# A change to a kernel

A Trainium2 kernel in raw Bass. Each change is traced through the code before it is run; then its result is given, and at the end why.

## The inputs

From the reference program:

~~~python
kernel_name = 'mk_sandwich_d1_jaxref_r8_afa092'
_drawn_inputs = setup_inputs
def setup_inputs(seed: int=0):
    np.random.seed(seed)
    _w = jnp.asarray
    def _L0_attn_setup():
        import jax, jax.numpy as jnp
        import numpy as np
        B, S, E, H = (4, 512, 128, 16)
        D = E // H
        def _phi(x):
            return jax.nn.elu(x) + 1.0
        key = jax.random.key(seed)
        k1, k2, k3 = jax.random.split(key, 3)
        x = jax.random.normal(k1, (B, S, E), dtype=jnp.float32)
        W_qkv = jax.random.normal(k2, (E, 3 * E), dtype=jnp.float32) * E ** (-0.5)
        b_qkv = jnp.zeros((3 * E,), dtype=jnp.float32)
        W_proj = jax.random.normal(k3, (E, E), dtype=jnp.float32) * E ** (-0.5)
        b_proj = jnp.zeros((E,), dtype=jnp.float32)
        return {'x': x, 'W_qkv': W_qkv, 'b_qkv': b_qkv, 'W_proj': W_proj, 'b_proj': b_proj}
    _L0_attn_in = _L0_attn_setup()
    def _L0_ffn_setup():
        import jax, jax.numpy as jnp
        import numpy as np
        EPS = 1e-05
        LN_EPS = 1e-05
        NUM_EXPERTS = 8
        TOP_K = 2
        HIDDEN = 128
        INTER = 256
        def _swiglu(x, wg, wu, wd):
            return jax.nn.silu(x @ wg) * (x @ wu) @ wd
        key = jax.random.key(seed)
        ks = jax.random.split(key, 10)
        B, S, H, I, E = (8, 512, HIDDEN, INTER, NUM_EXPERTS)
        std_h = 1.0 / np.sqrt(H)
        std_i = 1.0 / np.sqrt(I)
        return {'x': jax.random.normal(ks[0], (B, S, H), dtype=jnp.float32), 'ln_scale': jnp.ones((H,), dtype=jnp.float32), 'ln_bias': jnp.zeros((H,), dtype=jnp.float32), 'gate_w': jax.random.normal(ks[1], (E, H), dtype=jnp.float32) * 0.01, 'Wg': jax.random.normal(ks[2], (E, H, I), dtype=jnp.float32) * std_h, 'Wu': jax.random.normal(ks[3], (E, H, I), dtype=jnp.float32) * std_h, 'Wd': jax.random.normal(ks[4], (E, I, H), dtype=jnp.float32) * std_i, 'sWg': jax.random.normal(ks[5], (H, I), dtype=jnp.float32) * std_h, 'sWu': jax.random.normal(ks[6], (H, I), dtype=jnp.float32) * std_h, 'sWd': jax.random.normal(ks[7], (I, H), dtype=jnp.float32) * std_i}
    _L0_ffn_in = _L0_ffn_setup()
    _d = {'L0_attn_x': _L0_attn_in['x'], 'L0_attn_W_qkv': _L0_attn_in['W_qkv'], 'L0_attn_b_qkv': _L0_attn_in['b_qkv'], 'L0_attn_W_proj': _L0_attn_in['W_proj'], 'L0_attn_b_proj': _L0_attn_in['b_proj'], 'L0_ffn_ln_scale': _L0_ffn_in['ln_scale'], 'L0_ffn_ln_bias': _L0_ffn_in['ln_bias'], 'L0_ffn_gate_w': _L0_ffn_in['gate_w'], 'L0_ffn_Wg': _L0_ffn_in['Wg'], 'L0_ffn_Wu': _L0_ffn_in['Wu'], 'L0_ffn_Wd': _L0_ffn_in['Wd'], 'L0_ffn_sWg': _L0_ffn_in['sWg'], 'L0_ffn_sWu': _L0_ffn_in['sWu'], 'L0_ffn_sWd': _L0_ffn_in['sWd']}
    _x0 = _d['L0_attn_x']
    _d['L0_attn_x'] = jax.random.normal(jax.random.fold_in(jax.random.key(seed), 1), (8, 1024, 128), dtype=_x0.dtype)
    del _x0
    return _d
def setup_inputs(seed=0):
    import zlib
    import numpy as np
    out = dict(_drawn_inputs(seed))
    spreads = {'L0_attn_b_qkv': (0.0, 0.1),
     'L0_attn_b_proj': (0.0, 0.1),
     'L0_ffn_ln_scale': (1.0, 0.2),
     'L0_ffn_ln_bias': (0.0, 0.1)}
    factors = {}
    for name, (base, spread) in spreads.items():
        noise = np.random.default_rng([zlib.crc32(name.encode()), seed]).standard_normal(out[name].shape)
        drawn = base * np.exp(spread * noise) if base else spread * noise
        out[name] = jnp.asarray(drawn.astype(out[name].dtype))
    for name, factor in factors.items():
        out[name] = (out[name] * factor).astype(out[name].dtype)
    return out
~~~

## The kernel

This version passes the check below. Parts that the changes do not touch are left out, as marked.

~~~python
import concourse.bass as bass
from concourse import mybir
from contextlib import ExitStack
import functools
import itertools
import math
P = 128
E = 128
B, S = 8, 1024
NT = S // P
HEADS, D = 16, 8
INTER = 256
IC = INTER // P
NE = 8
TOK = B * S
W = 2 * P
CAP = TOK + W
ROW = E + 16
QU = 8
HALF = QU // 2
YB = 4
MIX = 4
LISTS = 6
N1 = LISTS * QU
N2 = 24
TABLE = N1 + N2
UNITS = TABLE - 1
HALVES = TABLE // HALF
GROUPS = TABLE // QU
SLOTS = NE * CAP + NE * W
PADS = 2 * (NE * W + NE * W)
TILES = 2
WSLOTS = 4
RING = 4
X_AHEAD = 3
BORDER_ROWS = {N1 - 3: (), N1 - 2: (N1,), N1 - 1: (N1 + 1,), N1: (N1 + 2, N1 + 3)}
BORDER_PACK = N1 - 2
DOWN_AFTER = 2
SLOTS_C = 4
LANES = 4
SEG = 3 * NE
ORDER = ("e", "e", "e", "s", "s", "e", "e", "s", "s", "e", "e", "e")
L_ORDER = ("e", "e", "e", "e", "s", "s", "s", "s", "e", "e", "e", "e")
PER_STEP = len(ORDER)
PLAIN_STEP = B + 1
# ... lines 46 to 54 stand in the diff
L_X1_OF_SLOT = {7: range(0, 2), 8: range(2, 4), 9: range(4, 6), 10: range(6, 7), 11: range(7, 8)}
# ... lines 56 to 62 stand in the diff
WARM = 10
COLUMNS_AT = 2
FILL_FIRST = 15
FILL_LAST = 7
PHI_NEXT_AT = (20, 23)
PHI_1_AT = (5, 9, 13, 16, 20)
THIRD = 0.375
X_STATS_AT = (16, 17, 18, 19, 21, 22, 24, 25)
PHI_AT = (15, 17, 20, 23, 25, 26, 29)
WEIGHTS_AT = (17, 19, 22, 23, 24, 25, 27)
ROUTER_AT = tuple(range(43, 59))
PRODUCTS_AT = (40, 47, 58, 66)
SLOTS_AT = (59, 60, 61, 62)
TABLE_AT = tuple(range(1, 36))
RANK_AT = 4
PACK_AT = 5
HEAD = ("d", "x", "k", "k", "d", "x", "k", "k")
MIX_AHEAD = 2
SUMS_SLOT = 1
ATTN_SLOT = (2, 2, 3, 3)
U_SLOT = (2, 3)
L_U_SLOT = (4, 4)
L_LOGITS_SLOT = 4
LOGITS_SLOT = 3
RANK_SLOT = 9
XN_SLOT = 10
Q_SLOT = 11
U_OF_SLOT = 1
L_U_OF_SLOT = 4
XN_OF_SLOT = {3: range(0, 1), 4: range(1, 3), 5: range(3, 4), 6: range(4, 6), 7: range(6, 7), 8: range(7, 8)}
FIRST_XNORM = 4
STAGES = 7
ROWS_AT = (4, 5)
LAST_ROWS_AT = (2, 4)
C_LOAD_AT = (58, 59, 60, 62, 63)
# ... lines 98 to 105 stand in the diff
EXP_SLOT = {B - 1: PER_STEP - 2, B: 5}
E_WEIGHTS_AT = (81, 82, 83, 84, 85)
L_WEIGHTS_AT = (68, 69, 70, 71, 81)
Y_EVERY = 4
LAST_ROWS_FROM = PLAIN_UNIT - 1
Y_BEHIND = 3
XNT_AT = 6
Q_AT = 6
XN_TILES = {1: range(0, 4), 2: range(4, 6), 4: range(6, 8)}
EXP_AT = 5
M_SPINE = 90
M_PHI_AT = (0, 1, 5, 8, 13, 18, 25)
M_X_STATS_AT = (41, 43, 45, 47, 49, 51, 52, 54, 56)
M_WEIGHTS_AT = (2, 3, 4, 6, 7, 9)
M_TAILS_AT = (10, 11, 12, 14, 15, 16, 17, 19, 20)
M_HIDDEN_AT = (25, 33, 38, 48, 53, 58, 62, 66, 70, 76, 80, 86)
M_TABLE_AT = tuple(range(21, 63))
M_ROUTER_AT = tuple(range(54, 71))
M_SLOTS_AT = (78, 79, 81, 82, 83)
L_SPINE = 124
L_HIDDEN_AT = (8, 13, 19, 25, 59, 66, 74, 82, 92, 102, 112, 122)
L_TABLE_AT = tuple(range(33, 48)) + tuple(range(83, 118))
L_ROUTER_AT = tuple(range(50, 67))
L_SLOTS_AT = (75, 76, 77, 78, 79)
P_STRAND = 6
KEEP = 2 * NT * E + NT
def program(nc, x, w_qkv, b_qkv, w_proj, b_proj, ln_scale, ln_bias, gate_w, wg, wu, wd, swg, swu, swd, out):
    f32, f32r, bf16, i32 = mybir.dt.float32, mybir.dt.float32r, mybir.dt.bfloat16, mybir.dt.int32
    ALU, ACT, AX = mybir.AluOpType, mybir.ActivationFunctionType, mybir.AxisListType
    ds = bass.ds
    x_v = x.rearrange("b (p t) f -> b p (t f)", t=NT)
    out_v = out.rearrange("b (p t) f -> b p (t f)", t=NT)
    wgu_dram = nc.dram_tensor("wgu_dram", (NE, P, 2 * INTER), f32, kind="Internal").ap()
    slots_dram = nc.dram_tensor("slots_dram", (SLOTS, ROW), f32, kind="Internal").ap()
    routed_dram = nc.dram_tensor("routed_dram", (2 * TOK + PADS, E), f32, kind="Internal").ap()
    routed_v = routed_dram[0:2 * TOK, :].rearrange("(b p t) f -> b p (t f)", b=B, p=P)
    ctx = ExitStack()
    with ctx:
        def sb(name, shape, dt=f32):
            return ctx.enter_context(nc.sbuf_tensor(name, shape, dt))
        def pb(name):
            return ctx.enter_context(nc.psum_tensor(name, [P, 512], f32))
        def sem(name):
            return ctx.enter_context(nc.semaphore(name))
        wqkv = sb("wqkv", [P, 3 * E])
        wgu = [sb("wgu_slots", [P, NE, 2 * INTER]), sb("pair_rows", [P, NE, 2 * INTER])]
        wdn = sb("wdn", [P, NE, IC * E])
        swgu = sb("swgu", [P, 2 * INTER])
        swdn = sb("swdn", [P, IC * E])
        means = sb("means", [P, IC * (NE + 1)])
# ... lines 156 to 198 left out
        sum_a, gap_a, mean_a = (sb(f"{i}_a", [P, NT]) for i in ("sum", "gap", "mean"))
        sum_r, gap_r, mean_r, var_r = (sb(f"{i}_r", [P, 2 * NT]) for i in ("sum", "gap", "mean", "var"))
# ... lines 201 to 243 left out
        to = sb("to", [P, SEG])
# ... lines 245 to 270 left out
        sq, r_t = sb("sq", [P, B, NT]), sb("r_t", [P, B - SUMMED, NT])
        r_c = sb("r_c", [P, len(C_GROUPS), 2 * NT])
        bank_t = [pb("bank_t0"), pb("bank_t1")]
        bank_p = [pb("bank_p0"), pb("bank_p1")]
        bank_g = [pb("bank_g0"), pb("bank_g1")]
        bank_h = [pb("bank_h0"), pb("bank_h1")]
        ring = [bank_g[0], bank_h[0], bank_g[1], bank_h[1]]
        gate_banks, up_banks = [bank_g[0], bank_p[0]], [bank_h[0], bank_p[1]]
        row_banks, y_banks = [bank_g[1], bank_t[0]], [bank_h[1], bank_t[1]]
        alone_row_banks, alone_y_banks = [bank_g[1], bank_p[0]], [bank_h[1], bank_p[1]]
# ... lines 281 to 301 left out
        sq_ready, tail_ps, sq_done = sem("sq_ready"), sem("tail_ps"), sem("sq_done")
# ... lines 303 to 307 left out
        dve_passed, pool_passed = sem("dve_passed"), sem("pool_passed")
        att_sb, pq_sb, pk_sb, kvm_sb = sem("att_sb"), sem("pq_sb"), sem("pk_sb"), sem("kvm_sb")
        x1_done = sem("x1_done")
        r_ready, oh_ready, slots_ready = sem("r_ready"), sem("oh_ready"), sem("slots_ready")
        hid_sb, yi_sb = sem("hid_sb"), sem("yi_sb")
        shid_sb = sem("shid_sb")
        pads_ready, table_ready = sem("pads_ready"), sem("table_ready")
        res_ready = sem("res_ready")
        lane_out = [sem("lane_out0"), sem("lane_out1"), sem("lane_out2"), sem("lane_out3")]
        pads_in = sem("pads_in")
        xb_in = [sem(f"xb_in{i}") for i in range(QU)]
        y_out = [[sem(f"y_out{i}_{t}") for t in range(TILES)] for i in range(YB)]
        stored = sem("stored")
        minus_set = sem("minus_set")
        pair_in = [sem(f"pair_in{i}") for i in range(SLOTS_C)]
        last_in = [sem(f"last_in{i}") for i in range(QUARTERS)]
        pair_sum, pair_read = sem("pair_sum"), sem("pair_read")
        def of(b, n, k=0):
            return b * n + k
        def is_int(b):
            return isinstance(b, int)
        def w_unit(i):
            return wgu[0][:, i % WSLOTS, :]
        def pair(b):
            places = [work[:, 1 + 2 * i:3 + 2 * i, :].rearrange("p a n -> p (a n)") for i in range(2)]
            places += [pad_rows[:, :, :].rearrange("p e n -> p (e n)")[:, 0:2 * NT * E], u_rows_[:, :, :, :].rearrange("p a t n -> p (a t n)")[:, 0:2 * NT * E]]
            return places[b % SLOTS_C].rearrange("p (t c n) -> p t c n", c=2, n=E)
        def kept(b, a, z):
            return keep[:, ds(b, 1), a:z].rearrange("p b n -> p (b n)")
        def u_bank(i):
            return bank_t[1 - i]
        def gate_bank(k):
            return gate_banks[k % 2 if k >= PLAIN else 0]
        def up_bank(k):
            return up_banks[k % 2 if k >= PLAIN else 0]
        def row_bank(n):
            if n < ALONE_UNIT:
                return row_banks[0]
            return (row_banks if n >= PLAIN_UNIT else alone_row_banks)[n % 2]
        def y_bank(n):
            if n < ALONE_UNIT - DOWN_AFTER:
                return y_banks[0]
            return (y_banks if n >= PLAIN_UNIT else alone_y_banks)[n % 2]
        def sy_bank(m, half):
            return alone_y_banks[half] if m == B - 1 else y_banks[0]
        def kv_bank(f, i):
            return (bank_g[0], bank_h[0], bank_p[0], bank_p[1])[i] if f >= MIX else bank_p[i % 2]
        def down_block(i):
            if i < IC:
                return swdn[:, i * E:(i + 1) * E]
# ... lines 358 to 364 stand in the diff
        def order(j):
            return ORDER if j + MIX < B else L_ORDER
        def slot_of(n):
            if n >= PLAIN_UNIT:
                return PLAIN + n - PLAIN_UNIT
            j, i = divmod(n, QU)
            return j * PER_STEP + [at for at, what in enumerate(order(j)) if what == "e"][i]
        def slots_of(step):
            j, shared, unit = step - MIX, 0, (step - MIX) * QU
            for i, what in enumerate(order(j) if step < PLAIN_STEP else ("e",) * QU):
                k = j * PER_STEP + i
                if what == "e":
                    yield k, unit, None
                    unit += 1
                else:
                    yield k, None, (shared // 2, shared % 2)
                    shared += 1
        def rows_before(n):
            return BORDER_ROWS.get(n, range(n + X_AHEAD, min(n + X_AHEAD + 1, UNITS)))
        def own_ring(m):
            return 0 <= m < MIX - 1
        def has(b):
            return 0 <= b < B
        block = ctx.enter_context(nc.Block())
        @block.sync
        def _(sp):
            def load_x(b):
                if b >= 2:
                    sp.wait_ge(x_loaded[b % 2], 16 * (b // 2))
                sp.dma_start(kept(b, 0, NT * E), x_v[b, :, :]).then_inc(x_loaded[b % 2], 16)
            load_x(0)
            sp.dma_start(wqkv[:, :], w_qkv).then_inc(qkv_loaded, 16)
            sp.dma_start(bias_row[:, :], b_qkv.rearrange("(a n) -> a n", a=1)).then_inc(qkv_loaded, 16)
            sp.dma_start(gate_t[:, :], gate_w.rearrange("e f -> f e"), allow_slow_non_contiguous=True).then_inc(w_loaded, 16)
            sp.dma_start(ln_sc[:, :], ln_scale.rearrange("(f a) -> f a", a=1)).then_inc(w_loaded, 16)
            sp.dma_start(ln_bi[:, :], ln_bias.rearrange("(f a) -> f a", a=1)).then_inc(w_loaded, 16)
            load_x(1)
            sp.dma_start(swgu[:, 0:INTER], swg).then_inc(sw_loaded, 16)
            sp.dma_start(swgu[:, INTER:2 * INTER], swu).then_inc(sw_loaded, 16)
            sp.dma_start(swdn[:, :].rearrange("p (c n) -> p c n", c=IC), swd.rearrange("(c p) n -> p c n", p=P)).then_inc(sw_loaded, 16)
            load_x(2)
            load_x(3)
            for h in range(2):
                e = slice(h * NE // 2, (h + 1) * NE // 2)
                stage = gu_stage[:, h, :].rearrange("p (e n) -> p e n", e=NE // 2)
                sp.dma_start(stage[:, :, 0:INTER], wg[e, :, :].rearrange("e p n -> p e n")).then_inc(ew_loaded, 16)
                sp.dma_start(stage[:, :, INTER:2 * INTER], wu[e, :, :].rearrange("e p n -> p e n")).then_inc(ew_loaded, 16)
            for e in range(NE):
                sp.dma_start(wdn[:, e, :].rearrange("p (c n) -> p c n", c=IC), wd[e, :, :].rearrange("(c p) n -> p c n", p=P)).then_inc(ew_loaded, 16)
            sp.wait_ge(ew_loaded, 16 * (4 + NE))
# ... lines 415 to 448 left out
                for q in range(QUARTERS):
                    at = slice(q * width, (q + 1) * width)
                    sp.dma_start(pair(B - 1).rearrange("p t c n -> p (t c n)")[:, at], routed_v[B - 1, :, at]).then_inc(last_in[q], 16)
            def store(b, i):
                sp.wait_ge(res_ready, i + 1)
                sp.dma_start(out_v[b, :, :], kept(b, 0, NT * E)).then_inc(stored, 16)
            def store_last():
                mid = NT // 2 * E
                for i, (a, z) in enumerate(((0, mid), (mid, 2 * mid))):
                    sp.wait_ge(res_ready, B + i)
                    sp.dma_start(out_v[B - 1, :, a:z], kept(B - 1, a, z)).then_inc(stored, 16)
            def rows_landed(batches):
                for lane in lane_out:
                    sp.wait_ge(lane, 16 * (2 * NT // LANES) * batches)
            def y_landed(units):
                for place in range(YB):
                    for done in y_out[place]:
                        sp.wait_ge(done, 16 * len([n for n in range(units) if n // HALF % YB == place]))
            sp.wait_ge(table_ready, 1)
            sp.wait_ge(w_out, 32)
            for n in range(WSLOTS):
                load_weights(n)
            rows_landed(2)
            for n in range(QU):
                load_unit(n)
            for n in range(UNITS - WSLOTS):
                j, i = divmod(n, QU)
                sp.wait_ge(up_ps, slot_of(n) + 1)
                if i == QU - WSLOTS and j < LISTS:
                    sp.wait_ge(table_ready, j + 2)
                load_weights(n + WSLOTS)
                if n in PADS_AT:
                    share = NE // len(PADS_AT)
                    load_pads(range(PADS_AT.index(n) * share, PADS_AT.index(n) * share + share))
                for half in range(2):
                    if j < LISTS and i == (ROWS_AT if j < LISTS - 1 else LAST_ROWS_AT)[half]:
                        sp.wait_ge(table_ready, j + 2)
                        sp.wait_ge(yi_sb, 2 * j + half + 1)
                        if j == LISTS - 1:
                            sp.wait_ge(pads_in, 16 * NE)
                        rows_landed(min(j + 3, B))
                        for at in range(half * HALF, half * HALF + HALF):
                            load_unit((j + 1) * QU + at)
                if N1 <= n < UNITS - QU:
                    if i % HALF == 0:
                        sp.wait_ge(yi_sb, n // HALF + 1)
                    load_unit(n + QU)
                if n == C_LOAD_AT[0]:
                    y_landed(FIRST_DONE)
# ... lines 498 to 504 stand in the diff
            for i, b in enumerate(STORES):
                store(b, i)
            store_last()
            sp.wait_ge(stored, 16 * (B + 1))
        @block.gpsimd
        def _(pool):
            g = nc.gpsimd
            n = [0]
            def link(ins):
                n[0] += 1
                ins.then_inc(setup, 1)
            link(g.memset(ident[:, :], 0.0))
            link(g.memset(ones[:, :], 1.0))
            link(g.memset(ones_bf[:, :], 1.0))
            link(g.memset(tri[:, :], 1.0))
            link(g.memset(head_mask[:, :], 1.0))
            link(g.memset(lower[:, :, :], 1.0))
            link(g.memset(took[:, 0:1], 0.0))
            link(g.memset(done[:, :], 0.0))
            link(g.memset(ends[:, 0:1], 0.0))
            link(g.memset(starts[:, :], float(NE * ((1 << SHIFT) + CAP))))
            for i in range(2):
                link(g.memset(u_row[i][:, :, E + 4:ROW], 0.0))
            link(g.memset(v1[:, :, E:E + 1], 1.0))
            link(g.memset(total[:, :], 0.0))
            link(g.memset(total_bf[:, :], 0.0))
            link(g.iota(rank_of[:, :], [[-1, NE]], base=NE, channel_multiplier=0, allow_small_or_imprecise_dtypes=True))
            for e in range(NE):
                link(g.memset(region[:, e:e + 1], float(e * CAP)))
            for e in range(NE):
                link(g.memset(expert_key[:, e:e + 1], float(e * ((1 << SHIFT) + CAP))))
            link(g.iota(first_row[:, :], [[W, N2]], base=0, channel_multiplier=0, allow_small_or_imprecise_dtypes=True))
            for i in range(QU):
                link(g.memset(powers[:, i:i + 1], float(NE ** i)))
            link(g.memset(unit_e[:, 0:2], 0.0))
            link(g.iota(tok2[:, :].rearrange("p (b t) -> p b t", b=B), [[2 * S, B], [2, NT]], base=0, channel_multiplier=2 * NT, allow_small_or_imprecise_dtypes=True))
            link(g.iota(unit_no[:, :], [[1, TABLE]], base=0, channel_multiplier=0, allow_small_or_imprecise_dtypes=True))
            pool.wait_ge(setup, n[0])
            link(g.affine_select(out=ident[:, :], in_=ident[:, :], compare_op=ALU.not_equal, fill=1.0, base=0, pattern=[[-1, P]], channel_multiplier=1))
            link(g.affine_select(out=tri[:, :], in_=tri[:, :], compare_op=ALU.is_gt, fill=0.0, base=0, pattern=[[1, P]], channel_multiplier=-1))
            link(g.affine_select(out=lower[:, :, :], in_=lower[:, :, :], compare_op=ALU.is_ge, fill=0.0, base=0, pattern=[[1, SEG], [-1, SEG]], channel_multiplier=0))
            link(g.affine_select(out=head_mask[:, :], in_=head_mask[:, :], compare_op=ALU.is_ge, fill=0.0, base=0, pattern=[[-D, HEADS]], channel_multiplier=1))
            pool.wait_ge(setup, n[0])
            g.affine_select(out=head_mask[:, :], in_=head_mask[:, :], compare_op=ALU.is_ge, fill=0.0, base=D - 1, pattern=[[D, HEADS]], channel_multiplier=-1).then_inc(consts, 1)
            pool.wait_ge(zero_rows, 2)
            link(g.iota(spare_rows[:, :, E:E + 1], [[2, TILES * NE], [0, 1]], base=2 * TOK + 2 * NE * W, channel_multiplier=2 * TILES * NE, allow_small_or_imprecise_dtypes=True))
            link(g.iota(pad_rows[:, :, E:E + 1], [[2 * P, TILES * NE], [0, 1]], base=2 * TOK, channel_multiplier=2, allow_small_or_imprecise_dtypes=True))
            pool.wait_ge(setup, n[0])
            pool.sem_inc(spares, 1)
# ... lines 554 to 585 left out
        def _(pe):
            mm = nc.tensor.matmul
            pe.wait_ge(consts, 1)
            def gate_sums():
                pe.wait_ge(setup_ps, 1)
                mm(bank_h[0][:, 0:NE], ones[:, :], gate_s[:, :], start=True, stop=True)
                mm(bank_h[0][:, NE:2 * NE], ln_bi_w[:, :], gate_t[:, :], start=True, stop=True).then_inc(setup_ps, 1)
            def attn(k, uses):
                pe.wait_ge(kvm_sb, of(k, 1, 1))
                pe.wait_ge(pq_sb, of(k, 2, 2))
                for i in uses:
# ... lines 597 to 600 left out
                    for h in range(2):
                        t = 2 * i + h
                        mm(bank_p[i % 2][:, 256 * h:256 * h + E + HEADS], pqT[:, t * P:(t + 1) * P], kvm[:, :], start=h == 0, stop=False)
                    sums = bank_p[i % 2][:, :].rearrange("p (h n) -> p h n", h=2)[:, :, E:E + HEADS]
                    mm(sums, ones_bf[:, 0:P], eps_z[:, :, :], start=False, stop=True).then_inc(attn_ps, 1)
            def transpose_xn(f, halves=range(2)):
                pe.wait_ge(xn_act, of(f, 1, 1))
                for i in halves:
# ... lines 609 to 620 left out
                    for t in range(4 * i, 4 * i + 4):
                        last = nc.tensor.transpose(bank_t[i][:, (t % 4) * P:(t % 4 + 1) * P], xn[:, t, 0:E], ident[:, :])
                    last.then_inc(xnT_ps, 1)
            def queries(f):
                for i in range(2):
# ... lines 626 to 628 left out
                    mm(bank_p[i][:, :], wqkv[:, 0:E], xnT[:, i * 512:(i + 1) * 512], start=True, stop=True).then_inc(q_ps, 1)
# ... lines 630 to 646 left out
            def sums(f):
                for t in range(NT):
                    if t % 2 == 0:
                        pe.wait_ge(pk_sb, of(f, 4, t // 2 + 1))
                    last = mm(bank_t[0][:, 0:E + 1], pk[:, t, :], v1[:, t, 0:E + 1], start=t == 0, stop=t == NT - 1)
                last.then_inc(sum_ps, 1)
            def shared(m, par, stage, tiles=range(4)):
# ... lines 654 to 656 left out
                first = m == 0 and half == 0
# ... lines 658 to 661 left out
                if first and stage == 0:
# ... lines 663 to 672 left out
                if stage in (2, 5):
                    gate_up(1, 0)
                    if not first:
                        pe.wait_ge(sy_sb, of(m, 2, half))
                    gate_up(1, 1)
                if stage in (4, 6):
                    if first:
# ... lines 680 to 694 left out
            def logits(k):
                for t in range(NT):
                    if t % 4 == 0:
                        pe.wait_ge(uT_sb, of(k, 2, t // 4 + 1))
                    last = mm(bank_t[1][:, t * NE:(t + 1) * NE], uT[:, t * P:(t + 1) * P], gate_c[:, :], start=True, stop=True)
                last.then_inc(logit_ps, 1)
            def ranks(m):
                pe.wait_ge(oh_ready, of(m, 1, 1))
                o = bank_t[1][:, 64:64 + (NT + 1) * NE]
# ... lines 704 to 709 left out
            def fill(bank, products):
                for _ in range(products):
                    mm(bank[:, 0:P], ident[:, :], ident[:, :], start=True, stop=True)
            def step(s, par):
# ... lines 714 to 716 left out
                if m == 0:
                    fill(bank_h[1], FILL_FIRST)
# ... lines 719 to 790 left out
            def mixed(s):
                m, first = s - 1, (s - MIX) * QU
# ... lines 793 to 795 left out
                kv, heads, rows = itertools.count(), itertools.count(first - DOWN_AFTER), itertools.count(first)
                if not has(s):
                    pe.wait_ge(att_sb, 4 * B)
                for what in HEAD:
                    if what == "d" and first:
                        n = next(heads)
                        down(n, e[n - first])
# ... lines 803 to 807 left out
                def down_of(i):
                    k_, n_, piece_ = slots[i]
                    if n_ is not None:
                        down(n_, e[n_ - first])
                    elif piece_[1]:
                        shared_down(k_, m, piece_[0])
                for i, (k, n, piece) in enumerate(slots):
# ... lines 815 to 836 left out
                    if piece is None:
                        if n + MIX_AHEAD < first + QU:
# ... lines 839 to 853 left out
            fill(bank_h[1], COLUMNS_AT)
            pe.wait_ge(qkv_loaded, 16 * 2)
            mm(bank_g[0][:, 0:3 * E], ones[:, :], wqkv[:, :], start=True, stop=False)
            pe.wait_ge(bias_ready, 2)
            mm(bank_g[0][:, 0:3 * E], ones[0:1, :], bias_row[:, :], start=False, stop=True).then_inc(column_ps, 1)
            fill(bank_h[1], WARM - COLUMNS_AT)
# ... lines 860 to 910 left out
            for b in range(SUMMED, B):
                sum_routed(b)
        @block.scalar
        def _(act):
            A = nc.scalar.activation
            def xnT_of(f, halves=range(2)):
                for i in halves:
                    act.wait_ge(xnT_ps, of(f, 2, i + 1))
                    A(xnT[:, i * 512:(i + 1) * 512], bank_t[i][:, :], ACT.Identity, bias=ones[:, 0:1]).then_inc(xnT_sb, 1)
            def exps_q(f):
                for i in range(2):
                    act.wait_ge(q_ps, of(f, 2, i + 1))
                    A(q_e[:, i, :], bank_p[i][:, :], ACT.Exp, bias=minus1[:, 0:1]).then_inc(q_exp, 1)
# ... lines 924 to 1036 left out
            def mixed(s):
                m, first = s - 1, (s - MIX) * QU
# ... lines 1039 to 1043 left out
                kv, heads, rows = itertools.count(), itertools.count(first - DOWN_AFTER), itertools.count(first)
                for what in HEAD:
                    if what == "d" and first:
# ... lines 1047 to 1052 left out
                def down_read(i):
                    _, n_, piece_ = slots[i]
# ... lines 1055 to 1058 left out
                for i, (k, n, piece) in enumerate(slots):
# ... lines 1060 to 1066 left out
                    if n is not None and n + MIX_AHEAD < first + QU:
# ... lines 1068 to 1083 left out
                        x1_of(m, x1_tiles[i])
            def c_norm(b):
                g = [b >= first for first, _ in C_GROUPS].count(True) - 1
                act.wait_ge(rc_ready, g + 1)
                for t in range(NT):
                    y = kept(b, (NT + t) * E, (NT + t + 1) * E)
                    at = (b - C_GROUPS[g][0]) * NT + t
                    ins = A(y, y, ACT.Copy, scale=r_c[:, g, at:at + 1])
                ins.then_inc(y_normed, 1)
            def early_squares():
                for b in range(SUMMED):
                    if b >= 2:
                        act.wait_ge(sq_ready, b - 1)
                    place = (v1, xn)[b % 2]
                    for t in range(NT):
                        if t % 4 == 0:
                            act.wait_ge(pair_read, 2 * b + t // 4 + 1)
                        ins = A(place[:, t, 0:E], kept(b, (NT + t) * E, (NT + t + 1) * E), ACT.Square, accum_out=sq[:, b, t:t + 1])
                        if t == NT - 1:
                            ins.then_inc(sq_ready, 1)
                        yield
            def squares(b):
                i = b - SUMMED
                place = hid_s[:, i, :, :] if i < 2 else act_s[:, :, :]
                n_t = NT // len(sum_banks(b))
                for t in range(NT):
                    if t % n_t == 0:
                        act.wait_ge(tail_ps, 2 * i + t // n_t + 1)
                    ins = A(place[:, t // 4, t % 4 * E:(t % 4 + 1) * E], summed(b, t), ACT.Square, accum_out=sq[:, b, t:t + 1])
                    if t == NT - 1 or b == B - 1 and t == NT // 2 - 1:
                        ins.then_inc(sq_done, 1)
            def plain(n):
                for row in rows_before(n):
                    x_of(row)
                silu_of(slot_of(n))
                if n >= N1 or n - DOWN_AFTER >= PLAIN_UNIT:
                    y_of(n - DOWN_AFTER)
            pieces = early_squares()
            for s in range(MIX, PLAIN_STEP):
                mixed(s)
            for i in range(DOWN_AFTER):
                y_of(PLAIN_UNIT - DOWN_AFTER + i)
            for i in range(X_AHEAD):
                x_of(PLAIN_UNIT + i)
            for n in range(PLAIN_UNIT, N1):
                plain(n)
            for n in range(N1, UNITS):
                plain(n)
                for _ in range(SQUARES_AT.get(n, 0)):
                    next(pieces, None)
# ... lines 1134 to 1147 stand in the diff
            base, n = [0], [0]
            def inc(ins):
                n[0] += 1
                ins.then_inc(dve, 1)
                return n[0]
            def wait(k=None):
                dv.wait_ge(dve, base[0] + (n[0] if k is None else k))
            def link(ins):
                inc(ins)
                wait()
            def rsqrt(dst, var, t):
                k = inc(v.tensor_scalar(dst.bitcast(i32), var.bitcast(i32), -0.5, float(0x5f3759df), ALU.mult, ALU.add))
                yield
                wait(k)
                k = inc(v.tensor_tensor(t, dst, dst, ALU.mult))
                yield
                wait(k)
                k = inc(v.tensor_tensor(t, t, var, ALU.mult))
                yield
                wait(k)
                k = inc(v.scalar_tensor_tensor(out=t, in0=t, scalar=-10.0 / 3.0, in1=t, op0=ALU.add, op1=ALU.mult))
                yield
                wait(k)
                k = inc(v.scalar_tensor_tensor(out=dst, in0=t, scalar=5.0, in1=dst, op0=ALU.add, op1=ALU.mult))
                yield
                wait(k)
                k = inc(v.tensor_tensor(t, dst, dst, ALU.mult))
                yield
                wait(k)
                k = inc(v.scalar_tensor_tensor(out=t, in0=t, scalar=-0.5 * THIRD ** 3, in1=var, op0=ALU.mult, op1=ALU.mult))
                yield
                wait(k)
                k = inc(v.scalar_tensor_tensor(out=dst, in0=t, scalar=1.5 * THIRD, in1=dst, op0=ALU.add, op1=ALU.mult))
                yield
                wait(k)
            def tile_stats(src, st):
                for t in range(NT):
                    k = inc(v.bn_stats(st(t), src(t)))
                    if t < NT - 1:
                        yield
                return k
            def moments(st, mean2, sums, gap, var, eps, k):
                wait(k)
                inc(v.scalar_tensor_tensor(out=sums, in0=st[:, :, 2], scalar=eps, in1=st[:, :, 5], op0=ALU.add, op1=ALU.add))
                k = inc(v.tensor_tensor(gap, st[:, :, 1], st[:, :, 4], ALU.subtract))
                yield
                inc(v.tensor_tensor(mean2, st[:, :, 1], st[:, :, 4], ALU.add))
                wait(k)
                k = inc(v.scalar_tensor_tensor(out=gap, in0=gap, scalar=0.25, in1=gap, op0=ALU.mult, op1=ALU.mult))
# ... lines 1197 to 1213 left out
            def bias_into_weights():
                dv.wait_ge(column_ps, 1)
                v.scalar_tensor_tensor(out=wqkv[:, :], in0=bank_g[0][:, 0:3 * E], scalar=-1.0 / E, in1=wqkv[:, :], op0=ALU.mult, op1=ALU.add).then_inc(bias_in, 1)
            def weights_setup():
# ... lines 1218 to 1223 left out
                v.tensor_copy(gate_b[:, :], bank_h[0][:, NE:2 * NE])
                v.scalar_tensor_tensor(out=gate_c[:, :], in0=bank_h[0][:, 0:NE], scalar=-1.0 / E, in1=gate_s[:, :], op0=ALU.mult, op1=ALU.add).then_inc(setup_ps, 1)
                yield
            def phi(f):
                for i in range(2):
                    dv.wait_ge(q_exp, of(f, 2, i + 1))
                    v.scalar_tensor_tensor(out=pqT[:, i * 512:(i + 1) * 512], in0=q_e[:, i, :], scalar=1.0, in1=bank_p[i][:, :],
# ... lines 1231 to 1239 left out
                v.tensor_tensor(kvm[:, 0:E].rearrange("p (h m) -> p h m", m=D), bank_t[0][:, 0:E].rearrange("p (h m) -> p h m", m=D),
                                head_mask[:, :].unsqueeze(2).to_broadcast([P, HEADS, D]), ALU.mult)
                v.tensor_scalar(kvm[:, E:E + HEADS], head_mask[:, :], bank_t[0][:, E:E + 1], None, ALU.mult).then_inc(kvm_sb, 1)
# ... lines 1243 to 1257 left out
            def attention(f):
                for i in range(4):
                    dv.wait_ge(attn_ps, of(f, 4, i + 1))
                    a = bank_p[i % 2][:, :].rearrange("p (h n) -> p h n", h=2)
# ... lines 1262 to 1326 left out
            def router(m, par):
                dv.wait_ge(logit_ps, of(m, 1, 1))
                c = inc(v.tensor_tensor(lg[:, :, :], bank_t[1][:, 0:NT * NE].rearrange("p (t e) -> p t e", e=NE), bc(r_4[:, :]), ALU.mult))
# ... lines 1330 to 1391 left out
            def slots(m, par):
                dv.wait_ge(rank_ps, of(m, 1, 1))
                wait(total_at[0])
                if m == B - 2:
                    inc(v.tensor_copy(cnt6[:, :], bank_t[1][:, 128:128 + NE]))
                cnt_at[0] = inc(v.tensor_copy(cnt[:, :], bank_t[1][:, 128:128 + NE]))
                v.tensor_tensor(pos[:, :, :], bank_t[1][:, 64:128].rearrange("p (t e) -> p t e", e=NE), per_e(region[:, :]), ALU.add).then_inc(rank_read, 1)
# ... lines 1399 to 1559 left out
            def step(s, par):
# ... lines 1561 to 1568 left out
                if s == 0:
                    for _ in side[0][0]:
                        for _ in range(FIRST_XNORM):
                            next(side[1][0], None)
                for i, _ in enumerate(main(s, par)):
# ... lines 1574 to 1579 left out
                for strand, _ in side:
                    for _ in strand:
                        pass
            def hiddens(s):
                for k, _, _ in slots_of(s):
# ... lines 1585 to 1589 left out
            def mixed(s, par):
# ... lines 1591 to 1607 left out
                for strand in (spine, *(strand for strand, _ in side)):
                    assert next(strand, side) is side
            for i, _ in enumerate(x_first(0, 0)):
# ... lines 1611 to 1618 left out
            for _ in weights_setup():
                pass
            for s in range(MIX):
                for _ in step(s, s % 2):
                    pass
# ... lines 1624 to 1645 left out
            def unit(n):
                if n % HALF == 0:
                    for _ in tails(n // HALF):
                        pass
                hidden(slot_of(n))
            def c_adds(b):
                routed, shared = pair(b), kept(b, NT * E, 2 * NT * E).rearrange("p (t n) -> p t n", n=E)
                half = [slice(0, NT // 2), slice(NT // 2, NT)]
                dv.wait_ge(pair_in[b % SLOTS_C], 16 * (b // SLOTS_C + 1))
                for h in range(2):
                    v.tensor_tensor(routed[:, half[h], 0, :], routed[:, half[h], 0, :], routed[:, half[h], 1, :], ALU.add).then_inc(pair_sum, 1)
                    yield
                for h in range(2):
                    dv.wait_ge(pair_sum, 2 * b + h + 1)
                    v.tensor_tensor(shared[:, half[h], :], shared[:, half[h], :], routed[:, half[h], 0, :], ALU.add).then_inc(pair_read, 1)
                    yield
            def root(r, sums, var, t):
                wait(inc(v.tensor_scalar(var, sums, 1.0 / E, LN_EPS, ALU.mult, ALU.add)))
                yield from rsqrt(r, var, t)
            def c_scale(g):
                first, batches = C_GROUPS[g]
                n_t = batches * NT
                dv.wait_ge(sq_ready, first + batches)
                yield from root(r_c[:, g, 0:n_t], sq[:, first:first + batches, :].rearrange("p b t -> p (b t)"), ve[:, 0:n_t], nt_[:, 0:n_t])
                dv.sem_inc(rc_ready, 1)
            def c_out(b, r, y_of, tiles=range(NT)):
                dv.wait_ge(x1_shifted, b + 1)
                for t in tiles:
                    x1 = kept(b, t * E, (t + 1) * E)
                    ins = v.scalar_tensor_tensor(out=x1, in0=y_of(t), scalar=r[:, t:t + 1], in1=x1, op0=ALU.mult, op1=ALU.add)
                    if t < tiles[-1]:
                        if t % 2:
                            yield
                ins.then_inc(res_ready, 1)
                yield
            def c_add_out(b):
                dv.wait_ge(y_normed, b - FUSED + 1)
                dv.wait_ge(x1_shifted, b + 1)
                v.tensor_tensor(kept(b, 0, NT * E), kept(b, 0, NT * E), kept(b, NT * E, 2 * NT * E), ALU.add).then_inc(res_ready, 1)
                yield
            def routed_sum(b, t):
                return kept(b, (NT + t) * E, (NT + t + 1) * E)
            def weave(a, z):
                for _ in itertools.zip_longest(a, z):
                    yield
            def own_root(b, tiles):
                t = slice(tiles.start, tiles.stop)
                yield from root(r_t[:, b - SUMMED, t], sq[:, b, t], ve[:, t], nt_[:, t])
            def routed_out(b):
                g = [b >= first for first, _ in C_GROUPS].count(True) - 1
                at = (b - C_GROUPS[g][0]) * NT
                return c_out(b, r_c[:, g, at:at + NT], functools.partial(routed_sum, b))
            def summed_out(b, tiles=range(NT)):
                return c_out(b, r_t[:, b - SUMMED, :], functools.partial(summed, b), tiles)
            def last_stage():
                yield from c_adds(0)
                yield from c_adds(1)
                yield from c_adds(2)
                yield from weave(c_scale(0), itertools.chain(c_adds(3), c_adds(4)))
# ... lines 1705 to 1722 stand in the diff
                mixed(s, s % 2)
            final = last_table()
            for n_ in range(PLAIN_UNIT, N1):
                unit(n_)
                for _ in range(P_STRAND):
                    next(final, None)
            assert not any(True for _ in final)
            rest = last_stage()
            for n_ in range(N1, UNITS):
                unit(n_)
                for _ in range(C_STRANDS.get(n_, 0)):
                    held = next(rest)
                    assert not held
            for _ in rest:
                pass
_INS = ['L0_attn_x', 'L0_attn_W_qkv', 'L0_attn_b_qkv', 'L0_attn_W_proj', 'L0_attn_b_proj', 'L0_ffn_ln_scale',
        'L0_ffn_ln_bias', 'L0_ffn_gate_w', 'L0_ffn_Wg', 'L0_ffn_Wu', 'L0_ffn_Wd', 'L0_ffn_sWg', 'L0_ffn_sWu', 'L0_ffn_sWd']
def kernel(**inputs):
    import numpy as _np
    import concourse.bacc as _bacc
    from concourse import mybir as _mybir
    from concourse.bass_utils import run_bass_kernel_spmd as _run
    nc = _bacc.Bacc("TRN2", target_bir_lowering=False, num_devices=1)
    arrays, args = {}, []
    for name in _INS:
        a = _np.ascontiguousarray(inputs[name])
        arrays[f"in_{name}"] = a
        args.append(nc.dram_tensor(f"in_{name}", a.shape, _mybir.dt.from_np(a.dtype), kind="ExternalInput").ap())
    args.append(nc.dram_tensor("out_dram", (B, S, E), _mybir.dt.float32, kind="ExternalOutput").ap())
    program(nc, *args)
    r = _run(nc, [arrays], core_ids=[0])
    return r.results[0]["out_dram"]
~~~

## The check

Each version is built for the chip and then run in the instruction-level simulator with its race detector on. The run must end, and the outputs must be finite and agree with the reference within bounds. A version can fail by a data race, a semaphore race, a deadlock, NaN or inf, wrong values, a read of memory that it has not written, or a refusal by the build. The simulator fills memory that was never written with NaN and refuses most reads of bytes that still belong to an earlier tile.

## Change 1, to the kernel above

~~~diff
--- before.py
+++ after.py
@@ -46,9 +46,9 @@
 PLAIN = (PLAIN_STEP - MIX) * PER_STEP
 PLAIN_UNIT = (PLAIN_STEP - MIX) * QU
 ALONE_UNIT = (B - MIX) * QU
-C_GROUPS = ((0, 1), (1, 2), (3, 2), (5, 1))
+C_GROUPS = ((0, 1), (1, 2), (3, 2))
 FUSED = 2
-STORES = (0, 1, 2, 4, 5, 6, 3)
+STORES = (0, 1, 4, 2, 3, 5, 6)
 X1_TILES = {2: range(0, 2), 3: range(2, 5), 4: range(5, 6), 5: range(6, 8)}
 X1_OF_SLOT = {5: range(0, 2), 6: range(2, 3), 7: range(3, 4), 8: range(4, 5), 9: range(5, 6), 10: range(6, 7), 11: range(7, 8)}
 CENTRE_AT = (0, 1, 2, 3, 4, 5)
@@ -56,7 +56,7 @@
 SIGNS_AT, BIAS_AT = 8, 18
 FIRST = 5
 FIRST_DONE = N1 + NE
-SECOND_DONE = 64
+SECOND_DONE = 63
 LN_EPS = 1e-5
 EPS = 1e-5
 SHIFT = 17
@@ -98,8 +98,7 @@
 C_STRANDS = {60: 3, 61: 3, 62: 3, 63: 3, 64: 3, 65: 3, 66: 2, 67: 4, 68: 3, 69: 3, 70: 2}
 SQUARES_AT = {61: 2, 62: 4, 63: 4, 64: 4, 65: 4, 66: 4, 67: 5, 68: 5, 69: 4, 70: 4}
 QUARTERS = 4
-SUMMED = B - 2
-BY_UNITS = 5
+SUMMED = B - 3
 PADS_AT = (38, 39, 40, 41)
 L_PADS_AT = (82, 83, 84)
 L_RANK_SLOT = 7
@@ -358,7 +357,7 @@
             return wdn[:, (i - IC) // IC, (i - IC) % IC * E:((i - IC) % IC + 1) * E]
         scaled = wgu[1][:, :, :].rearrange("p e n -> p (e n)").rearrange("p (c n) -> p c n", n=E)
         def sum_banks(b):
-            return ((bank_g[0], bank_p[0]), (bank_h[0], bank_p[1], bank_t[1], bank_h[1]))[b - SUMMED]
+            return ((bank_g[1], bank_t[0]), (bank_g[0], bank_p[0]), (bank_h[0], bank_p[1], bank_t[1], bank_h[1]))[b - SUMMED]
         def summed(b, t):
             n_t = NT // len(sum_banks(b))
             return sum_banks(b)[t // n_t][:, t % n_t * E:(t % n_t + 1) * E]
@@ -498,7 +497,7 @@
                 if n in C_LOAD_AT:
                     load_pair(C_LOAD_AT.index(n))
             y_landed(SECOND_DONE)
-            for b in range(BY_UNITS, B - 1):
+            for b in range(SUMMED, B - 1):
                 load_pair(b)
             y_landed(UNITS)
             load_last_pair()
@@ -1134,14 +1133,12 @@
             for n in range(UNITS - DOWN_AFTER, UNITS):
                 y_of(n)
             act.wait_ge(hid_sb, PLAIN + UNITS - PLAIN_UNIT)
-            for _ in range(BY_UNITS * NT - sum(SQUARES_AT.values())):
+            for _ in range(SUMMED * NT - sum(SQUARES_AT.values())):
                 next(pieces)
             c_norm(2)
-            for _ in pieces:
-                pass
-            squares(SUMMED)
             c_norm(3)
-            squares(SUMMED + 1)
+            for b in range(SUMMED, B):
+                squares(b)
         @block.vector
         def _(dv):
             v = nc.vector
@@ -1705,18 +1702,19 @@
                 yield from routed_out(0)
                 yield from c_scale(1)
                 yield True
-                yield from routed_out(1)
-                yield from weave(c_scale(2), c_adds(5))
+                yield from weave(c_scale(2), routed_out(1))
+                yield from routed_out(4)
                 yield from c_add_out(2)
-                yield from weave(c_scale(3), routed_out(4))
+                yield from c_add_out(3)
                 dv.wait_ge(sq_done, 1)
-                yield from weave(own_root(B - 2, range(NT)), routed_out(5))
-                yield from summed_out(B - 2)
-                yield from c_add_out(3)
+                yield from own_root(5, range(NT))
+                yield from summed_out(5)
+                dv.wait_ge(sq_done, 2)
+                yield from own_root(6, range(NT))
                 first, second = range(NT // 2), range(NT // 2, NT)
-                dv.wait_ge(sq_done, 2)
-                yield from own_root(B - 1, first)
                 dv.wait_ge(sq_done, 3)
+                yield from weave(own_root(B - 1, first), summed_out(6))
+                dv.wait_ge(sq_done, 4)
                 yield from weave(own_root(B - 1, second), summed_out(B - 1, first))
                 yield from summed_out(B - 1, second)
             for s in range(MIX, PLAIN_STEP):
~~~

### Trace

1. Hunks in order.
 - `C_GROUPS` loses `(5, 1)`, so `r_c` shrinks to 3 groups. `STORES` becomes (0,1,4,2,3,5,6).
 - `SECOND_DONE` goes from 64 to 63. It is used only in `y_landed(SECOND_DONE)`, on the `y_out` semaphores.
 - `SUMMED` goes from 6 to 5 and `BY_UNITS` is removed. `r_t` grows to [P,3,8].
 - `sum_banks` gains `(bank_g[1], bank_t[0])` for batch 5. Batch 6 keeps g0/p0 and batch 7 keeps its four banks.
 - The SP loop becomes `range(SUMMED, B - 1)`.
 - The ACT tail becomes `c_norm(2)`, `c_norm(3)`, then `squares` for 5, 6, 7.
 - The DVE `last_stage` is reordered, and `c_adds(5)`, `c_scale(3)` and `routed_out(5)` go.

2. Constants: QU=8, HALF=4, YB=4, N1=48, TABLE=72, UNITS=71, PLAIN_UNIT=40. The SP loads before and after are `load_pair(5)` and `load_pair(6)`. The pair slots are 1 and 2, as before, and `load_last_pair` takes slot 3. Their former users are batches 1, 2 and 3, whose `c_adds` remain. `pair_read` now ends at 10 instead of 12. The printed readers need at most 2*4+2=10 (`early_squares`, b=4), so that closes. The waits inside `load_pair` are left out.

3. Do the `last_stage` yields still match `C_STRANDS`? The strands total 3*6+2+4+3+3+2=32. The yields are 12 for `c_adds(0..2)`, 8 for the weave of `c_scale(0)` with eight adds, 4 for `routed_out(0)` (after t=1,3,5 and the end) and 8 for `c_scale(1)`. That is 32, and `yield True` is the 33rd, after the unit loop. `assert not held` holds.

4. Squares: `SQUARES_AT` sums to 2+20+10+8=40, and `SUMMED * NT` is 40, so the extra range is empty. The 40th `next` has already issued `sq_ready`'s fifth increment before its yield. `c_scale(2)` waits for sq_ready ≥ 3+2=5, so this is met. It writes `r_c[:, 2, 0:16]`. `rc_ready` reaches 3, which is what `c_norm(3)` needs (g=2, wait 3); `c_norm(2)` needs 2.

5. Could ACT and DVE wait on each other? DVE runs `c_scale(2)` woven with `routed_out(1)`, then `routed_out(4)`, then `c_add_out(2)` with y_normed ≥ 1 and `c_add_out(3)` with y_normed ≥ 2. ACT runs both norms before any `squares`, and each needs only an rc_ready that DVE has already raised. No cycle appears. `routed_out(4)` uses at=8, `r_c[:,2,8:16]`, and the weave runs `c_scale(2)` to its last `wait(k)` before that.

6. `sq_done`: batch 5 gives 1, batch 6 gives 2, batch 7 gives 3 at t=3 and 4 at t=7. DVE waits 1, 2, 3, 4 in that order. `tail_ps` thresholds are 1,2 / 3,4 / 5..8, which fits two, two and four banks. The increments in `sum_routed` are left out.

7. Result order: `res_ready` is raised for 0,1,4,2,3,5,6, then the two halves of 7. `store(b,i)` waits i+1 along `STORES` in the same order, and `store_last` waits 8 and 9. This matches.

8. Scratch of `squares`: i=0,1 use `hid_s`, and i=2 now uses `act_s`. ACT has waited `hid_sb` for `PLAIN + UNITS - PLAIN_UNIT`, so DVE's hidden products are finished. `tail_ps` comes from PE after its earlier downs in queue order, which covers `hid_s` reads. `ve`/`nt_`: `own_root(6)` ends before `own_root(7, first)` starts; the halves of 7 use columns 0:4 and 4:8.

9. Banks: batch 5 lands in g1 and t0, the row banks of the plain units. Row 70 is read from g1 and row 69 from t0 by ACT, before the gate products that need those rows; PE must have had the rows to run units 69 and 70. At the end DVE reads g1/t0 after sq_done ≥ 1, while ACT reads g0/p0 and PE writes the four other banks. These are disjoint. The head of `sum_routed` is left out, so only the printed pairing can be checked.

10. `SECOND_DONE`: is unit 62 enough by row count? Batches 0..6 hold 7*2048=14336 pairs, or 56 full units of 256. Eight experts add at most 7 partial units, giving 63. That explains the constant, provided the final table lists those units first, which is left out.

11. Does the wait for 63 mean that units 0..62 have landed? `y_landed` does `sp.wait_ge(done, 16 * len([n for n in range(units) if n // HALF % YB == place]))` for each `y_out[place][t]`. The semaphore is per place, and each place is shared by four consecutive units. Places 0..2 with units=63: 16 units each (for example 56..59 in place 2), a wait of 256. Place 3 owns 12..15, 28..31, 44..47 and 60..63. With units=63 only 60, 61, 62 count, so the wait is 15*16=240.

12. Unit 63 increments the same two place-3 semaphores. Is it held back until SP has passed? Nothing printed on SP does that. The last SP iteration, n=66, waits only up_ps for unit 66, and no printed wait makes the stores of 63 follow `y_landed`. The yi_sb handshake is per half (`n // HALF + 1`), and `tails(n // HALF)` also works by half, so the stores of 60..63 belong to one half and can be in flight together. The issuing lines are left out.

13. Can unit 63's increments make up the 240? The Trainium skill's DMA page states that a DMA's 16 increments come from engines that finish independently, and that with two DMAs in flight on one semaphore a wait for the first can pass on early increments of the second. So 240 can be 224 plus some of unit 62's and some of unit 63's. Then SP would issue `load_pair(5)` and `load_pair(6)` while rows of unit 62 are still on their way.

14. Did other targets have this? 56 ends at unit 55, the end of half 13, so all of place 1's increments up to then are counted. 64 ends at unit 63, the end of half 15. 71 is every unit that exists, so nothing later increments. Only 63 falls inside a half with another increment to come. Correction to step 10: the row bound may hold, yet the semaphore cannot tell unit 62 from unit 63.

15. Weighing: counts, order of stores, banks and scratch close on the printed lines. The fault met first is the wait at 240 on `y_out3_*`, which different store DMAs can satisfy; a data race on `routed_dram` is its consequence. What remains open is whether the left-out store lines order unit 63 after unit 62's landing. The forecast is a semaphore race at `y_landed(63)`.

Verdict before the run: it fails with a semaphore race (chance of passing: 27 in 100).

### Result

The version failed with a semaphore race.

~~~text
SemaphoreRace: SP (I-2376) waits for semaphore $197 y_out3_0 >= 240, which can be met by Pool (I-3487) (incremented it to 208), Pool (I-3495) (incremented it to 224), Pool (I-3503) (incremented it to 240) and also by Pool (I-3495) (incremented it to 224), Pool (I-3503) (incremented it to 240), Pool (I-3511) (incremented it to 256): on hardware the wait may pass after either.
~~~

## Trying a fix

Steps 11 to 14 found this. `y_out3_0 >= 240` is `y_landed(63)` counting 60, 61 and 62, and the increment to 256 is unit 63's, in the same half and unordered. `SECOND_DONE = 63` set it off; the count has to end on a half, so 64 again.

~~~diff
--- before.py
+++ after.py
@@ -57,5 +57,5 @@
 FIRST = 5
 FIRST_DONE = N1 + NE
-SECOND_DONE = 63
+SECOND_DONE = 64
 LN_EPS = 1e-5
 EPS = 1e-5
~~~

With 64 the wait on place 3 is 256, all of its units 12 to 15, 28 to 31, 44 to 47 and 60 to 63; places 0 to 2 stay at 256, and place 0 next increments for unit 64, as in the passing version. The regrouped batches stay. The risk is a second fault hidden so far: the left-out `tail_ps` increments, the waits on banks g1 and t0 for batch 5, or the waits in `load_pair` on fewer `pair_read` increments. Chance of passing: 71 in 100.

The patched version passed the check.

The run confirms that a target at the end of the half closes the race and that no second fault shows in the simulator; the patched version was not run on a chip. The patch cures the wait. It takes back one line: SP also waits for unit 63 before `load_pair(5)`. "the count has to end on a half" is too wide: `y_landed(UNITS)` ends at 71, inside a half, and no later unit exists. That the increment to 256 "is unit 63's" rests on left-out lines.

## Why change 1 failed

The deciding rule is on the DMA page of the Trainium skill: engines finish independently, and DMAs in flight on one semaphore can fill each other's count. For a `>=` wait that counts DMA increments, as here, an uncounted increment is harmless only when ordered after the wait or after the increments counted. Before the change the target covered the whole half, so reaching it needed every increment of that half.

A chip can be harmed: SP could issue `load_pair(5)` or `load_pair(6)` before an earlier unit's rows have landed in `routed_dram`.

The trace in hindsight. Steps 11 to 13 decided it. Step 13 pictured unit 62 as the late one, but the message's second set leaves out the earliest of the increments it names, so the late unit need not be 62. Step 15's "after unit 62's landing" is likewise narrower than the message.

Step 14 holds, with its exception for 71. Step 12 rested on left-out store lines; the result settles that no ordering there protects the wait. Steps 2, 6 and 9 also left unseen lines open; the pass of the patched version shows no fault in them in the simulator.

To carry over. When a completion target on a semaphore shared by several DMAs is lowered, check that every increment it no longer counts is ordered after the wait or after the increments it counts; here a target inside a four-unit half was unsafe, while one at the half's end was sound.
